# Pacing of the second-layer gathers on the GpSimd queue, and their time in the stage planner

A Trainium2 kernel in raw Bass, reviewed for correctness before it was run.

## The reference

~~~python
import numpy as np
import jax
import jax.numpy as jnp
def _softmax(x, axis=-1):
    return jax.nn.softmax(x, axis=axis)
def _gelu(x):
    return jax.nn.gelu(x, approximate=True)
def _silu(x):
    return jax.nn.silu(x)
def _sigmoid(x):
    return jax.nn.sigmoid(x)
def _layernorm(x, axis=-1, eps=1e-05):
    m = jnp.mean(x, axis=axis, keepdims=True)
    v = jnp.var(x, axis=axis, keepdims=True)
    return (x - m) / jnp.sqrt(v + eps)
def _scatter_add(tgt, idx, src, axis=0):
    return tgt.at[idx].add(src)
def _segment_sum(src, seg, n):
    return jax.ops.segment_sum(src, seg, n)
kernel_name = 'mk_adj_resnorm_d2_adj_r2_a765ba'
def setup_inputs(seed: int=0):
    np.random.seed(seed)
    _w = jnp.asarray
    def _rec_inputs():
        import jax
        import jax.numpy as jnp
        _gk = jax.random.key(seed)
        x = -0.0005207 + 1.001 * jax.random.normal(jax.random.fold_in(_gk, 1), (2048, 256), jnp.float32)
        _w = (1.0 + jnp.arange(2048, dtype=jnp.float32)) ** (-0.5)
        _w = _w / _w.mean()
        _pij = jnp.clip(0.00195312 * _w[:, None] * _w[None, :], 0.0, 1.0)
        _a = jax.random.uniform(jax.random.fold_in(_gk, 2), (2048, 2048)) < _pij
        adj = _a.astype(jnp.int32)
        return (x, adj)
    x, adj = _rec_inputs()
    def _L0_gnn_setup():
        import jax, jax.numpy as jnp
        import numpy as np
        HEAD_SIZE = 8
        QK_DIM = 256
        V_DIM = 256
        N = 2048
        ATT_DIM = QK_DIM // HEAD_SIZE
        SCALE = ATT_DIM ** (-0.5)
        NEG_FILL = jnp.float32(-9000000000000000.0)
        key = jax.random.key(seed)
        k1, k2, k3, k4 = jax.random.split(key, 4)
        x1 = jax.random.normal(k1, (N, QK_DIM), dtype=jnp.float32)
        x2 = jax.random.normal(k2, (N, QK_DIM), dtype=jnp.float32)
        v = jax.random.normal(k3, (N, V_DIM), dtype=jnp.float32)
        adj = jax.random.randint(k4, (N, N), 0, 2, dtype=jnp.int32)
        return {'x1': x1, 'x2': x2, 'v': v, 'adj': adj}
    _L0_gnn_all = _L0_gnn_setup()
    _L0_gnn_in = {k: v for k, v in _L0_gnn_all.items() if k in ('x2', 'v')}
    del _L0_gnn_all
    def _L1_gnn_setup():
        import jax, jax.numpy as jnp
        import numpy as np
        B, IN_F, OUT_F, H = (1024, 256, 256, 8)
        D = OUT_F // H
        key = jax.random.key(seed)
        ks = jax.random.split(key, 4)
        x = jax.random.normal(ks[0], (B, IN_F), dtype=jnp.float32)
        W_w = jax.random.normal(ks[1], (OUT_F, IN_F), dtype=jnp.float32) * (1.0 / np.sqrt(IN_F))
        W_b = jnp.zeros((OUT_F,), dtype=jnp.float32)
        a = jax.random.normal(ks[2], (2 * D, 1), dtype=jnp.float32) * 0.1
        adj = jax.random.randint(ks[3], (B, B), 0, 2, dtype=jnp.int32)
        return {'x': x, 'adj': adj, 'W_w': W_w, 'W_b': W_b, 'a': a}
    _L1_gnn_all = _L1_gnn_setup()
    _L1_gnn_in = {k: v for k, v in _L1_gnn_all.items() if k in ('W_w', 'W_b', 'a')}
    del _L1_gnn_all
    return {'x': x, 'adj': adj, 'L0_gnn_x2': _L0_gnn_in['x2'], 'L0_gnn_v': _L0_gnn_in['v'], 'L1_gnn_W_w': _L1_gnn_in['W_w'], 'L1_gnn_W_b': _L1_gnn_in['W_b'], 'L1_gnn_a': _L1_gnn_in['a']}
def reference(x, adj, L0_gnn_x2, L0_gnn_v, L1_gnn_W_w, L1_gnn_W_b, L1_gnn_a):
    import jax
    import jax.numpy as jnp
    def _L0_gnn_ref(x1, x2, v, adj):
        import jax, jax.numpy as jnp
        import numpy as np
        HEAD_SIZE = 8
        QK_DIM = 256
        V_DIM = 256
        N = 2048
        ATT_DIM = QK_DIM // HEAD_SIZE
        SCALE = ATT_DIM ** (-0.5)
        NEG_FILL = jnp.float32(-9000000000000000.0)
        n = x1.shape[0]
        q = x1.reshape(n, HEAD_SIZE, -1).transpose(1, 0, 2) * SCALE
        k = x2.reshape(n, HEAD_SIZE, -1).transpose(1, 0, 2)
        vv = v.reshape(n, HEAD_SIZE, -1).transpose(1, 0, 2)
        scores = jnp.einsum('hnd,hmd->hnm', q, k)
        scores = jnp.where(adj > 0, scores, NEG_FILL)
        attn = jax.nn.softmax(scores, axis=-1)
        out = jnp.einsum('hnm,hmd->hnd', attn, vv)
        return out.transpose(1, 0, 2).reshape(n, -1)
    def _L1_gnn_ref(x, adj, W_w, W_b, a):
        import jax, jax.numpy as jnp
        import numpy as np
        B, IN_F, OUT_F, H = (1024, 256, 256, 8)
        D = OUT_F // H
        Bn = x.shape[0]
        h = (x @ W_w.T + W_b).reshape(Bn, H, D)
        a_src, a_dst = (a[:D, 0], a[D:, 0])
        s_src = jnp.einsum('bhd,d->bh', h, a_src)
        s_dst = jnp.einsum('bhd,d->bh', h, a_dst)
        e = jax.nn.leaky_relu(s_src[:, None, :] + s_dst[None, :, :], negative_slope=0.2)
        e = jnp.where(adj[:, :, None] == 0, jnp.float32(-1000000000.0), e)
        attn = jax.nn.softmax(e, axis=1)
        h_prime = jnp.einsum('ijh,jhd->ihd', attn, h).reshape(Bn, H * D)
        return jax.nn.elu(h_prime)
    x = _layernorm(x + _L0_gnn_ref(x, L0_gnn_x2, L0_gnn_v, adj), axis=-1)
    x = _layernorm(x + _L1_gnn_ref(x, adj, L1_gnn_W_w, L1_gnn_W_b, L1_gnn_a), axis=-1)
    return x
_drawn_inputs = setup_inputs
def setup_inputs(seed=0):
    import zlib
    import numpy as np
    out = dict(_drawn_inputs(seed))
    spreads = {'L1_gnn_W_b': (0.0, 0.1)}
    factors = {}
    for name, (base, spread) in spreads.items():
        noise = np.random.default_rng([zlib.crc32(name.encode()), seed]).standard_normal(out[name].shape)
        drawn = base * np.exp(spread * noise) if base else spread * noise
        out[name] = jnp.asarray(drawn.astype(out[name].dtype))
    for name, factor in factors.items():
        out[name] = (out[name] * factor).astype(out[name].dtype)
    return out
~~~

## The kernel before

This version passed the check below.

Parts that the change does not touch are left out, as marked.

~~~python
from contextlib import ExitStack
import concourse.bass as bass
from concourse import mybir
F32 = mybir.dt.float32
BF16 = mybir.dt.bfloat16
I32 = mybir.dt.int32
I16 = mybir.dt.int16
ALU = mybir.AluOpType
ACT = mybir.ActivationFunctionType
AX_X = mybir.AxisListType.X
ts = bass.ts
P = 128
H = 8
SLOPE = 0.2
EPS = 1e-5
NEG0 = 9000000000000000.0
NEG1 = 1000000000.0
STEPS = (1 + 3 * H + 5, 1 + 5 * H + 8)
ELU_AT = 1 + 5 * H + 1
BIG = 2.0 ** 100
TINY = 1e-30
TOP = 8
RUN = 16
RING = (24, 44)
TURNED = 24
WEIGHTED = (3, 10)
BASE = 0x3C00
PLACES_AHEAD = 64
CHUNKS = (16, 8, 6, 5, 5, 4, 4, 4, 4, 4, 3, 3, 3, 3, 3, 3)
SEGS = (16,) + (8,) * 2 + (4,) * 7 + (2,) * 6
BIG_TILE = 0
GROUPS = ((1,), (0,), (10, 11, 12, 13), (6, 7, 8, 9), (4, 5), (2, 3), (14, 15))
KEEP = (24, 0, 16, 16, 24, 24, 16)
BIG_GROUP = 1
REACH = (32, 128, 32, 32, 32, 32, 32)
RUN_ON = 10
AHEAD = 1.5
FORESIGHT = 0.1
V_FIRST = 15
# ... lines 40 to 131 left out
class Order:
    def __init__(self):
        self.stages, self.last = {}, {}
    def put(self, engine, time, rank, stage, *after, lag=0.15, holds=None, frees=None):
        after = {a for a in after if a}
        if stage[0] in self.last:
            after.add(self.last[stage[0]])
        self.last[stage[0]] = stage
        self.stages[stage] = (engine, time, rank, after, lag, holds, frees)
    def chains(self, followers):
        open_ends = {stage: len(followers.get(stage, [])) for stage in self.stages}
        done = [stage for stage, n in open_ends.items() if n == 0]
        chain = {}
        for stage in done:
            engine, time, _, after, lag, _, _ = self.stages[stage]
            chain[stage] = time + max((chain[f] + (0.0 if self.stages[f][0] == engine else lag) for f in followers.get(stage, [])), default=0.0)
            for a in after:
                open_ends[a] -= 1
                if open_ends[a] == 0:
                    done.append(a)
        return chain
    def flat(self):
        followers, missing, ready = {}, {}, {}
        for stage, (_, _, _, after, _, _, _) in self.stages.items():
            missing[stage], ready[stage] = len(after), 0.0
            for a in after:
                followers.setdefault(a, []).append(stage)
        chain = self.chains(followers)
# ... lines 160 to 170 left out
        while len(out) < len(self.stages):
            begin, engine = min((max(engines[e], min(earliest(st) for st in some)), e) for e, some in able.items() if some)
            stage = min((st for st in able[engine] if earliest(st) <= begin), key=ranks.get)
            able[engine].remove(stage)
            _, time, _, _, lag, holds, frees = self.stages[stage]
            end = begin + time
            engines[engine], self.begins[stage], self.ends[stage] = end, begin, end
            if holds:
                free[holds] = float("inf")
            if frees:
                free[frees] = end + lag
            out.append(stage)
            for other in followers.get(stage, []):
                e = self.stages[other][0]
                ready[other] = max(ready[other], end + (0.0 if e == engine else lag))
                missing[other] -= 1
                if missing[other] == 0:
# ... lines 188 to 190 left out
def all_stages(plan):
    NG, NK, NQ = len(GROUPS), len(plan.order), plan.n_chunks
    o = Order()
    put = o.put
    parts_of = [4 if SEGS[t] > 4 else 2 for t in plan.order]
    where = [(layer, g, i) for layer in range(2) for g in range(NG) for i in range(len(plan.batches[layer, g]))]
    def last_rows(k):
        return ("rows", k, parts_of[k] - 1, parts_of[k])
    def piece(i):
        return [p for g in range(NG) for p in plan.pieces[g] if p[1] == i][0]
    def listed(q):
        g = plan.group_of_q(q)
        return ("find_big", (q - plan.q0[g]) // 4 * 4 + 3) if g == BIG_GROUP else ("find", g)
    def turned(layer, q):
        if layer:
            return ("choose", q)
        return [("copy_edges", a, m) for g in range(NG) for a, m in plan.quads[g] if a <= q < a + m][0]
    def last_pens(name, g):
        return (name, g, len(plan.pen_turns[g]) - 1)
    def scored(b):
        _, g, i = where[b]
        return ("score", 0, g, i // 2 * 2)
    def last_sums(layer, k):
        return ("sums",) + [w for w in where if w[0] == layer and k in plan.ended_in(*w)][0]
    def list_stages(g):
        n, k0, rank = len(GROUPS[g]), plan.k0[g], g - AHEAD
        for k in range(k0, k0 + n):
            big = plan.order[k] == BIG_TILE
            put("SP", 0.5, rank, ("load", k), ("sign", k - 2) if k >= 2 else None, lag=5.0)
            put("ACT", 2.1, rank - 0.2, ("sign", k), ("load", k), last_rows(k - 2) if k >= 2 else None)
            for p in range(parts_of[k]):
                time = (3.35 if big else 0.8 if parts_of[k] == 4 else 1.3) + (1.25 if p == 0 else 0.0) + (2.5 if big else (0.9 if KEEP[g] == 16 else 1.35) if p == parts_of[k] - 1 else 0.0)
                kept_free = g and not big and p == parts_of[k] - 1
                put("DVE", time, rank, ("rows", k, p, parts_of[k]), ("sign", k), ("pack", g - 1) if kept_free else None, ("check", g - 1 - (g - 1 == BIG_GROUP)) if kept_free else None)
        put("ACT", 0.4, rank - 0.2, ("count", g), ("sign", k0 + n - 1))
        put("POOL", 0.25, rank, ("filled", g), ("sign", k0 + n - 1))
        put("PE", 0.5, rank, ("prefix", g), ("sign", k0 + n - 1), listed(plan.q0[g] - 1) if g else None)
        put("DVE", 0.5, rank, ("place", g), ("prefix", g), ("count", g))
        put("DVE", 0.35 if g == BIG_GROUP else 0.6, rank, ("pack", g), ("place", g), last_rows(k0 + n - 1))
        if g != BIG_GROUP:
            put("ACT", 0.4 * n + 0.2, rank - 0.1, ("check", g), last_rows(k0 + n - 1))
        for k, i, c, m in plan.pieces[g]:
            put("ACT", 0.14 * m + 0.1, rank - 0.2, ("far", k, i, c, m), ("place", g), ("select",) + piece(i - 2) if i >= 2 else None)
            put("DVE", 0.04 * m + 0.06, rank, ("select", k, i, c, m), ("far", k, i, c, m))
        put("PE", 1.0, rank, ("move", g), ("pack", g), o.last["select"])
        put("DVE", 0.6 if g == BIG_GROUP else 1.9, rank, ("find", g), ("move", g), ("flags", g - 2) if g >= 2 else None)
        put("POOL", 0.9, rank, ("flags", g), ("find", g), last_pens("turn_pens", g - 2) if g >= 2 else None)
        for i in range(len(plan.pen_turns[g])):
            put("PE", 0.6, rank, ("turn_pens", g, i), ("flags", g), holds="pt")
            put("ACT", 0.5, rank, ("copy_pens", g, i), ("turn_pens", g, i), frees="pt")
        if g == BIG_GROUP:
            for c in range(CHUNKS[BIG_TILE]):
                put("PE", 0.85, rank, ("move_big", c), ("find", g), ("copy_big", c - 1) if c else None)
                put("ACT", 0.65, rank, ("copy_big", c), ("move_big", c), ("find_big", c - 2) if c >= 2 else None)
                put("DVE", 0.62, rank, ("find_big", c), ("copy_big", c))
    def gather_stages(layer, g):
        for q in range(plan.q0[g], plan.q0[g] + plan.C[g]):
            after = [("weigh",) + where[plan.batch_of[layer, q - RING[layer]]]] if q >= RING[layer] else []
            if layer == 0:
                after += [listed(q), ("mean_v", 3) if q >= V_FIRST else None]
            else:
                after += [("store", NK - 1), ("weigh",) + where[len(where) // 2 - 1], ("back", 1, plan.behind(q) - 1) if plan.behind(q) else None]
            put("POOL", 1.25, 100 * layer + g, ("gather", layer, q), *after, lag=2.5)
    def edge_stages(layer, g):
        n, rank = layer * NG + g, 100 * layer + g
        early = rank - (1.3 if layer else 0.3)
        b0, nb = plan.batch0[layer, g], len(plan.batches[layer, g])
        last = ("weigh",) + where[b0 + nb - 1]
        if layer == 0:
            m, k0 = len(GROUPS[g]), plan.k0[g]
            put("POOL", 0.6 * m, rank - 0.5, ("left_1", g), ("x", g), ("queries", g - 2, len(plan.batches[0, g - 2]) - 1) if g >= 2 else None)
            put("POOL", 0.6 * m, rank - 0.5, ("left_2", g), ("left_1", g))
            for i, (c0, m) in enumerate(plan.batches[0, g]):
                put("PE", 0.36 * m, rank, ("queries", g, i), ("left_2", g), ("move", g), scored(b0 + i - 2) if b0 + i >= 2 else None)
            for i in range(0, nb, 2):
                some = plan.batches[0, g][i:i + 2]
                c = some[-1][0] + some[-1][1]
                put("DVE", 0.62 * sum(m for _, m in some) + 0.05, rank, ("score", 0, g, i), ("queries", g, i + len(some) - 1), ("gather", 0, plan.q0[g] + c - 1),
                    ("turn", 0, g - 2) if g >= 2 else None)
            scores = o.last["score"]
        else:
            put("DVE", 0.65, early, ("score", 1, g), ("add_src", g), ("gather", 1, (plan.q0[g] + plan.C[g] - 1) | 1), ("turn",) + divmod(n - 2, NG))
            scores = ("score", 1, g)
        for q, m in plan.quads[g] if layer == 0 else []:
            put("PE", 0.1 * m + 0.15, rank + 0.5, ("turn_edges", q, m), ("move", g), holds="pt")
            before = ("sums",) + where[plan.batch_of[0, q + m - 1 - TURNED]] if q + m > TURNED else None
            put("ACT", 0.13 * m + 0.1, rank + 0.5, ("copy_edges", q, m), ("turn_edges", q, m), before, frees="pt")
        one_before = bank_before(plan, n)
        put("PE", 0.7, early, ("turn", layer, g), scores, one_before and ("weigh",) + where[one_before - 1], listed(NQ - 1) if n == NG - 1 else None)
        put("DVE", 2.0 if g == BIG_GROUP else 1.4, early, ("scan", layer, g), ("turn", layer, g), last_pens("copy_pens", g), ("exp",) + divmod(n - 1, NG) if n else None)
        put("ACT", 0.35, early, ("exp", layer, g), ("scan", layer, g), ("back",) + divmod(n - 1, NG) if n else None)
        put("PE", 0.5, early, ("back", layer, g), ("exp", layer, g))
        for i, (c0, m) in enumerate(plan.batches[layer, g]):
            b = b0 + i
            had = plan.place_before(b)
            put("DVE", 0.34 * m, rank - 0.1, ("weigh", layer, g, i), ("back", layer, g), ("sums",) + where[plan.reporting(had)] if had is not None else None)
            firsts = [plan.k0[g] + j for j, t in enumerate(GROUPS[g]) if c0 <= plan.c_first[t] < c0 + m]
            for k in firsts:
                before = layer * NK + k - 2
                put("ACT", 0.3, rank - 0.5, ("diagonal", layer, k), ("filled", g), (("norm" if before < NK + 1 else "norm_a"), (before - 1) % NK) if before >= 1 else None)
                free = ("norm" if before < NK else "norm_a", before % NK) if before >= 0 else None
                put("PE", 0.6, rank - 0.2, ("fill", layer, k), ("diagonal", layer, k), ("copy_mean", layer), free)
            put("PE", 0.62 * m, rank - 0.1, ("sums", layer, g, i), ("weigh", layer, g, i), turned(layer, plan.q0[g] + c0 + m - 1), *[("fill", layer, k) for k in firsts])
    def tile_stages(layer, k, rank):
        end = last_sums(layer, k)
        if layer == 0:
            put("DVE", 1.2, rank - 0.2, ("norm", k), end, ("x", plan.group_of_k(k)), ("normed", k - 4) if k >= 4 else None)
            put("ACT", 1.0, rank - 0.3, ("spread_of", k), ("norm", k), ("project", k - 2) if k >= 2 else None)
            put("POOL", 1.1 if ends_layer(k) else 1.4, rank - 0.3, ("shift", k), ("spread_of", k))
            put("DVE" if ends_layer(k) else "ACT", 0.4 if ends_layer(k) else 0.65, rank - 0.3, ("normed", k), ("shift", k))
            bank = None if k == NK - 1 else "pt"
            put("PE", 0.75, rank - 0.2, ("turn_norm", k), ("normed", k), scored(len(plan.reports) // 2 - 1) if bank is None else None, holds=bank)
            put("ACT", 0.9, rank - 0.3, ("copy_norm", k), ("turn_norm", k), ("project", k - 2) if k >= 2 else None, frees=bank)
            put("PE", 1.7 if k < 8 else 2.25, rank - 0.2, ("project", k), ("copy_norm", k), None if bank is None else ("evac", k - 1) if k else ("copy_w",))
            put("ACT", 0.7, rank - 0.3, ("evac", k), ("project", k), ("store", k - 2) if k >= 2 else None)
            put("SP", 0.5, rank - 2, ("store", k), ("evac", k), lag=2.2)
            g = plan.group_of_k(k)
            if k == plan.k0[g] + len(GROUPS[g]) - 1:
                put("POOL", 0.7, rank - 0.3, ("spread", g), ("evac", k))
        else:
            put("DVE", 0.7, rank - 0.2, ("norm_a", k), end, ("emit", k - 4) if k >= 4 else ("normed", NK - 4 + k))
            put("ACT", 0.9, rank - 0.3, ("elu", k), ("norm_a", k), ("norm_b", k - 2) if k >= 2 else None)
            put("DVE", 1.05, rank - 0.2, ("norm_b", k), ("elu", k))
# ... lines 314 to 317 left out
            put("ACT", 0.65, rank - 0.3, ("emit", k), ("refine", k // 2), ("out", k - 2) if k >= 2 else None)
            put("SP", 0.5, rank - 2, ("out", k), ("emit", k), lag=2.2)
    put("SP", 0.0, 0.0, ("v",), lag=18.0)
    put("SP", 9.5, 0.5, ("w",), ("load", 4), lag=4.0)
    put("PE", 2.2, 0.0, ("sum_w",), ("w",), ("copy_mean", 0))
    put("ACT", 0.7, 0.0, ("copy_w",), ("sum_w",))
    put("POOL", 1.7, 0.0, ("split_b",), ("copy_w",))
    for g in range(NG):
        put("SP", 0.5 if g > 1 else 0.0, g - 1.0 if g > 1 else 0.0, ("x", g), ("load", max(plan.k0[g] + len(GROUPS[g]) - 1, 5)) if g > 1 else None, lag=5.0 if g > 1 else (10.0, 12.0)[g])
    for j in range(4):
        put("PE", 3.9 if j < 3 else 2.6, 0.0, ("mean_v", j), ("v",))
# ... lines 329 to 341 left out
    for q in range(NQ):
        put("DVE", 0.14, 97, ("choose", q), ("normed", NK - 1))
    put("POOL", 1.6, 60, ("bad",), ("place", NG - 1), ("check", NG - 1))
    put("PE", 0.2, 95, ("bad_sum",), ("bad",), ("copy_mean", 1))
    put("DVE", 0.2, 95, ("needed",), ("bad_sum",))
# ... lines 347 to 359 left out
def general_pass(nc, block, x, xT, adj, kT, v, wT, w_b, a, out, sdT_dram, needed, out_stored, seen):
    N, C = x.shape
    D = C // H
    NT = N // P
    NB = N // 512
    SCALE = float(D) ** -0.5
    with ExitStack() as ctx:
        def sb(name, shape, dt=F32):
            return ctx.enter_context(nc.sbuf_tensor(name, shape, dt))
        def psum(name, shape):
            return ctx.enter_context(nc.psum_tensor(name, shape, F32))
        def sem(name):
            return ctx.enter_context(nc.semaphore(name))
# ... lines 373 to 409 left out
        S = [{n: sem(f"{n}{layer}") for n in names} for layer in range(2)]
# ... lines 411 to 634 left out
def edge_pass(nc, block, x, adj, kv, w_nat, wT, w_b, a, out, table, needed, out_stored):
    seen = {}
    N, C = x.shape
    D = C // H
    NT = N // P
    D1 = D + 1
    CV = H * D1
    CG = CV + H
    CX = CG + H
    SCALE = float(D) ** -0.5
    plan = Plan()
    NG = len(GROUPS)
    MAXG = max(len(g) for g in GROUPS)
    MAXK = max(KEEP)
    M0 = TOP * SEGS[BIG_TILE] * 2
    with ExitStack() as ctx:
        def sb(name, shape, dt=F32):
            return ctx.enter_context(nc.sbuf_tensor(name, shape, dt))
        def psum(name, shape):
            return ctx.enter_context(nc.psum_tensor(name, shape, F32))
        def sem(name):
            return ctx.enter_context(nc.semaphore(name))
# ... lines 657 to 689 left out
        vals = search_flat[:, 2 * N:3 * N].bitcast(BF16).rearrange("p (i n) -> p i n", i=2)
        far = search_flat[:, 3 * N:4 * N].bitcast(BF16).rearrange("p (i n) -> p i n", i=2)
        sign_row = sb("e_sign_row", [P, NT, 2])
        signs = sign_row[:, :, 0]
        row_of = sb("e_row_of", [P, plan.n_chunks])
        raw = sb("e_raw", [P, TOP * max(SEGS[1:])], BF16)
        raw0 = sb("e_raw0", [P, M0], BF16)
        kept = sb("e_kept", [P, MAXG, MAXK], BF16)
        slots = sb("e_slots", [P, MAXG * (MAXK + 3)])
        slot_hi = sb("e_slot_hi", [P, 2, MAXG * (MAXK + 3)], BF16)
        slot_lo = sb("e_slot_lo", [P, 2, MAXG * (MAXK + 3)], BF16)
        held = sb("e_held", [P, MAXG * MAXK])
        full8 = sb("e_full8", [P, NT])
        kth = sb("e_kth", [P, NT])
        found_n = sb("e_found_n", [P, NT])
        end = sb("e_end", [P, NT])
        filled = sb("e_filled", [P, NT])
        half = sb("e_half", [P, NT])
        middle = sb("e_middle", [P, NT])
        mid = sb("e_mid", [P, NT])
        val0 = sb("e_val0", [P, M0])
        hit0 = sb("e_hit0", [P, M0])
        count0 = sb("e_count0", [P, M0])
        rank0 = sb("e_rank0", [P, M0], BF16)
        hi0 = sb("e_hi0", [P, M0], BF16)
        lo0 = sb("e_lo0", [P, M0], BF16)
        manyb = hi0[0:3, 0:P]
        slot_e = sb("e_slot_e", [P, 2, 2 * M0])
        rel1 = sb("e_rel1", [P, 16])
        spare = hit0
        src = sb("e_src", [P, plan.n_chunks, H])
        rel = sb("e_rel", [P, 2, 16])
        rel_end = sb("e_rel_end", [P, 2, 16])
        match = sb("e_match", [P, 16 * MAXK])
        col_f = sb("e_col_f", [P, 16])
        col_i = sb("e_col_i", [P, plan.n_chunks], I32)
        flags = sb("e_flags", [P, 2, 2, 18 * H], BF16)
        sel_rows = sb("e_sel_rows", [P, plan.n_chunks * P], BF16)
        sel_edges = sb("e_sel_edges", [P, TURNED, P])
        pens = sb("e_pens", [P, plan.pens_width], BF16)
        ring = sb("e_ring", [P, RING[0], C + CV])
        ring_flat = ring[:].rearrange("p r c -> p (r c)")
        rings = [ring, ring_flat[:, 0:RING[1] * CG].rearrange("p (r c) -> p r c", c=CG)]
        v_all = ring_flat[:, RING[0] * (C + CV) - NT * CV:]
        prod = sb("e_prod", [P, 2, 2 * C])
        score = sb("e_score", [P, 2, 18, H])
        run = sb("e_run", [P, 3 * P])
        shifted = sb("e_shifted", [P, P])
        ones = shifted
        weight_t = sb("e_weight_t", [P, P])
        weighted_0 = sb("e_weighted", [P, WEIGHTED[0], 2 * CV])
        left_flat = left[:].rearrange("p a b k c -> p (a b k c)")
        weighted = [weighted_0[:, i, :] for i in range(WEIGHTED[0])] + [left_flat[:, C + i * 2 * CV:C + (i + 1) * 2 * CV] for i in range(WEIGHTED[1] - WEIGHTED[0])]
        rden = sb("e_rden", [P, H])
        y = sb("e_y", [P, 4, C])
        below_zero = left[:, 0, 0, 0, :]
        elu = prod[:, 0, :].rearrange("p (i c) -> p i c", c=C)
        y_out = prod[:, 1, :].rearrange("p (i c) -> p i c", c=C)
        xts = [sb("e_xt", [P, C]), count0]
        norms = sb("e_norms", [P, 3, 4])
        total, neg_mean, squares = norms[:, 0, :], norms[:, 1, :], norms[:, 2, :]
        var_eps = sb("e_var_eps", [P, 4])
        minus_half = sb("e_minus_half", [P, 1])
        eps = sb("e_eps", [P, 1])
        guess = sb("e_guess", [P, 4])
        guessed = sb("e_guessed", [P, 4])
        log_var = sb("e_log_var", [P, 4])
        rstd = sb("e_rstd", [P, 4])
        shift = sb("e_shift", [P, 4])
        bad = sb("e_bad", [P, 5, NT])
        bad_sum = sb("e_bad_sum", [1, 1])
        pl = psum("e_pl", [P, 512])
        pt = psum("e_pt", [P, 512])
        pq = [psum(f"e_pq{i}", [P, 512]) for i in range(2)]
        po = [psum(f"e_po{i}", [P, 512]) for i in range(2)]
        pj = psum("e_pj", [P, 512])
        pc = psum("e_pc", [P, 512])
        softmax = [pc, pl]
        S = {}
        def s(name):
            if name not in S:
                S[name] = sem("e_" + name)
            return S[name]
        ring_loaded = [sem(f"e_ring_loaded{i}") for i in range(RING[0])]
        adj_loaded = [sem(f"e_adj_loaded{i}") for i in range(2)]
        x_loaded = [sem(f"e_x_loaded{i}") for i in range(NG)]
        table_stored = [sem(f"e_table_stored{i}") for i in range(2)]
        stages = all_stages(plan)
        turns_before, src_turns_before = {}, {}
        u = u_src = 0
        for stage in stages:
            if stage[0] in ("turn_edges", "turn_pens", "turn_norm"):
                turns_before[stage], src_turns_before[stage] = u, u_src
                u += 1
            elif stage[0] == "turn_src":
                turns_before[stage], src_turns_before[stage] = u, u_src
                u_src += 1
        def turn_bank_free(eng, stage):
            at_least(eng, "turns_copied", turns_before[stage])
            at_least(eng, "src_added", src_turns_before[stage])
        def edges_turned(q):
            return [turns_before[st] for st in turns_before if st[0] == "turn_edges" and st[1] <= q < st[1] + st[2]][0]
        def pens_turned(g):
            return turns_before["turn_pens", g, len(plan.pen_turns[g]) - 1]
        def sel(q):
            return sel_rows[:, q * P:(q + 1) * P]
        def landing(layer, q):
            return ring_loaded[q % RING[0] if layer == 0 else q % RING[1] // 2]
        def arrived(eng, layer, q):
            if layer == 0:
                eng.wait_ge(landing(0, q), 16 * (q // RING[0] + 1))
            else:
                before = len([i for i in range(plan.n_chunks) if i % RING[0] == q % RING[1] // 2])
                eng.wait_ge(landing(1, q), 16 * before + 32 * (q // RING[1] + 1))
        def at_least(eng, name, n):
            if n > 0:
                eng.wait_ge(s(name), n)
        def lens(g):
            return len(GROUPS[g]), plan.k0[g], plan.q0[g], plan.C[g]
        def pens_at(g, i):
            at = plan.pens_at[g][i]
# ... lines 811 to 864 left out
                    sp.wait_ge(s("row_ready"), k + 1)
                    sp.dma_start(table[t * P:(t + 1) * P, :], hx[:, k % 2, :]).then_inc(table_stored[k % 2], 16)
                elif stage[0] == "out":
                    k = stage[1]
                    t = plan.order[k]
                    if k == NT - 1:
                        seen["sp"] = sp.value_load(needed, min_val=0, max_val=1)
                    sp.wait_ge(s("emitted"), k + 1)
                    sp.dma_start(out[t * P:(t + 1) * P, :], y_out[:, k % 2, :]).then_inc(out_stored[k % 2], 16)
        @block.gpsimd
        def _(pool):
            own = Steps(pool, s("pool_step"))
            nc.gpsimd.iota(code[:], pattern=[[1, N]], base=BASE + 1, channel_multiplier=0, allow_small_or_imprecise_dtypes=True).then_inc(s("const_ready"), 1)
            own.did(nc.gpsimd.iota(first_rows[:], pattern=[[0, 1]], base=P * plan.order[0], channel_multiplier=1))
            own.did(nc.gpsimd.memset(ident[:], 0.0))
            own.did(nc.gpsimd.memset(ones[:], 1.0))
            own.wait()
            nc.gpsimd.affine_select(out=below[:], in_=ones[:], compare_op=ALU.is_gt, fill=0.0, base=0,
                                    pattern=[[1, P]], channel_multiplier=-1).then_inc(s("const_ready"), 1)
            nc.gpsimd.affine_select(out=ident[:], in_=ident[:], compare_op=ALU.not_equal, fill=1.0, base=0,
                                    pattern=[[-1, P]], channel_multiplier=1).then_inc(s("const_ready"), 1)
            nc.gpsimd.iota(edge_at[:], pattern=[[P, 16]], base=0, channel_multiplier=1, allow_small_or_imprecise_dtypes=True).then_inc(s("const_ready"), 1)
            nc.gpsimd.iota(place_no[:], pattern=[[1, MAXK]], base=0, channel_multiplier=0, allow_small_or_imprecise_dtypes=True).then_inc(s("const_ready"), 1)
            nc.gpsimd.iota(row_no[:], pattern=[[1, P]], base=1, channel_multiplier=0, allow_small_or_imprecise_dtypes=True).then_inc(s("const_ready"), 1)
            nc.gpsimd.iota(sign_row[:, :, 1], pattern=[[0, NT]], base=1, channel_multiplier=1, allow_small_or_imprecise_dtypes=True).then_inc(s("const_ready"), 1)
            nc.gpsimd.iota(part_no[:], pattern=[[0, 1]], base=0, channel_multiplier=1, allow_small_or_imprecise_dtypes=True).then_inc(s("const_ready"), 1)
            for k, t in enumerate(plan.order):
                nc.gpsimd.memset(tile_base[:, k:k + 1], float(P * plan.c_first[t])).then_inc(s("const_ready"), 1)
            nc.gpsimd.indirect_dma_start(out=xres[:, 0, :], out_offset=None, in_=x, in_offset=bass.IndirectOffsetOnAxis(ap=first_rows[:], axis=0)).then_inc(x_loaded[0], 16)
            pool.wait_ge(s("const_ready"), 3)
            nc.gpsimd.tensor_copy(identb[:], ident[:]).then_inc(s("const_ready"), 1)
            nc.gpsimd.memset(kth[:], 0.0).then_inc(s("const_ready"), 1)
            nc.gpsimd.memset(mean_w[:], 1.0 / N).then_inc(s("const_ready"), 1)
            own.did(nc.gpsimd.memset(flags[:], 0.0))
            nc.gpsimd.memset(a_diag[:], 0.0).then_inc(s("cleared"), 1)
            nc.gpsimd.memset(w_ext[:, :, 0:CV], 0.0).then_inc(s("cleared"), 1)
            nc.gpsimd.memset(b_row[:, 0:CV], 0.0).then_inc(s("cleared"), 1)
            pool.wait_ge(s("cleared"), 3)
            nc.gpsimd.memset(b_row[:, 0:CV].rearrange("p (h e) -> p h e", e=D1)[:, :, D:D1], 1.0).then_inc(s("cleared"), 1)
            nc.gpsimd.memset(eps[:], EPS).then_inc(s("const_ready"), 1)
            nc.gpsimd.memset(minus_half[:], -0.5).then_inc(s("const_ready"), 1)
            for k, t in enumerate(plan.order):
                nc.gpsimd.memset(caps[:, k:k + 1], float(P * CHUNKS[t] + BASE) + 0.75).then_inc(s("const_ready"), 1)
            for stage in stages:
                if stage[0] == "gather":
                    _, layer, q = stage
                    if q >= RING[layer]:
                        pool.wait_ge(s("weighted_ready"), plan.batch_of[layer, q - RING[layer]] + 1)
                    if layer == 0:
                        pool.wait_ge(s("found"), plan.found_by(q))
                        if q >= V_FIRST:
                            pool.wait_ge(s("mean_summed"), 1)
                    elif q == 0:
                        for i in range(2):
                            pool.wait_ge(table_stored[i], 16 * (NT // 2))
                        pool.wait_ge(s("weighted_ready"), plan.batch0[1, 0])
                    if layer and plan.behind(q) > plan.behind(q - 1):
                        pool.wait_ge(s("weight_turned"), NG + plan.behind(q))
                    nc.gpsimd.indirect_dma_start(out=rings[layer][:, q % RING[layer], :], out_offset=None, in_=kv if layer == 0 else table,
                                                 in_offset=bass.IndirectOffsetOnAxis(ap=col_i[:, q:q + 1], axis=0)).then_inc(landing(layer, q), 16)
                elif stage[0] == "left_1":
                    g = stage[1]
                    n, k0, _, _ = lens(g)
                    pool.wait_ge(x_loaded[g], 16)
                    if g >= 2:
                        pool.wait_ge(s("queries_moved"), plan.batch0[0, g - 1])
                    own.did(nc.gpsimd.tensor_tensor(left[:, g % 2, 0, 0:n, :], xres[:, k0:k0 + n, :], upper(xres[:, k0:k0 + n, :]), ALU.subtract))
                    own.wait()
                elif stage[0] == "left_2":
                    g = stage[1]
                    n, k0, _, _ = lens(g)
                    nc.gpsimd.tensor_tensor(left[:, g % 2, 1, 0:n, :], left[:, g % 2, 0, 0:n, :], upper(left[:, g % 2, 0, 0:n, :]), ALU.subtract).then_inc(s("parts_ready"), 1)
                elif stage[0] == "shift":
                    k = stage[1]
                    one = slice(k % 4, k % 4 + 1)
                    pool.wait_ge(s("var_ready"), k + 1)
                    at_least(pool, "normed", k - 3)
                    own.did(nc.gpsimd.tensor_scalar(var_eps[:, one], squares[:, one], 1.0 / C, EPS, ALU.mult, ALU.add))
                    own.wait()
                    if ends_layer(k):
                        nc.gpsimd.tensor_tensor(rstd[:, one], var_eps[:, one], minus_half[:], ALU.pow).then_inc(s("shift_ready"), 1)
                        continue
                    own.did(nc.gpsimd.tensor_tensor(rstd[:, one], var_eps[:, one], minus_half[:], ALU.pow))
                    own.wait()
                    nc.gpsimd.tensor_tensor(shift[:, one], neg_mean[:, one], rstd[:, one], ALU.mult).then_inc(s("shift_ready"), 1)
                elif stage[0] == "split_b":
                    pool.wait_ge(s("w_ready"), 3)
                    own.did(nc.gpsimd.tensor_scalar(less[:, 0:1], part_no[0:3, :], 0.5, -1.0, ALU.is_gt, ALU.mult))
                    own.did(nc.gpsimd.tensor_scalar(less[:, 1:2], part_no[0:3, :], 1.5, -1.0, ALU.is_gt, ALU.mult))
                    own.did(nc.gpsimd.memset(onesb, 1.0))
                    for j in range(2):
                        own.did(nc.gpsimd.tensor_copy(b_parts, b_row[:]))
                        own.wait()
                        own.did(nc.gpsimd.tensor_scalar(b_less, b_parts, less[:, j:j + 1], None, ALU.mult))
                        own.wait()
                        own.did(nc.gpsimd.tensor_tensor(b_row[:], b_row[:], b_less, ALU.add))
                        own.wait()
                    nc.gpsimd.tensor_copy(b_parts, b_row[:]).then_inc(s("bias_split"), 1)
                elif stage[0] == "filled":
                    g = stage[1]
                    n, k0, _, _ = lens(g)
                    pool.wait_ge(s("sgn_ready"), k0 + n)
                    nc.gpsimd.tensor_scalar(filled[:, k0:k0 + n], signs[:, k0:k0 + n], 0.0, TINY, ALU.is_equal, ALU.max).then_inc(s("filled_ready"), 1)
                elif stage[0] == "flags":
                    g = stage[1]
                    C_g = plan.C[g]
                    pool.wait_ge(s("list_read"), g + 1)
                    pool.wait_ge(s("const_ready"), N_LIST)
                    if g >= 2:
                        pool.wait_ge(s("edges_turned"), pens_turned(g - 2) + 1)
                    own.wait()
                    rels = rel[:, g % 2, 0:C_g].unsqueeze(2).to_broadcast([P, C_g, H])
                    ends = rel_end[:, g % 2, 0:C_g].unsqueeze(2).to_broadcast([P, C_g, H])
                    to = [flags[:, g % 2, i, H:(C_g + 1) * H].rearrange("p (c h) -> p c h", h=H) for i in range(2)]
                    own.did(nc.gpsimd.tensor_scalar(to[0], rels, 0.0, -BIG, ALU.is_equal, ALU.mult))
                    nc.gpsimd.tensor_scalar(to[1], ends, -1.0, -BIG, ALU.is_equal, ALU.mult).then_inc(s("flags_ready"), 1)
                elif stage[0] == "bad":
                    pool.wait_ge(s("mid_ready"), NG)
                    pool.wait_ge(s("kept_checked"), NG - 1)
                    pool.wait_ge(s("const_ready"), N_CONST)
                    own.wait()
# ... lines 986 to 1004 left out
        def _(act):
            own = Steps(act, s("act_step"))
            nc.scalar.preload_act_table_set("natural_log_exp_and_others")
            for stage in stages:
# ... lines 1009 to 1020 left out
                elif stage[0] == "check":
                    g = stage[1]
                    n, k0, _, _ = lens(g)
                    K = KEEP[g]
# ... lines 1025 to 1046 left out
                elif stage[0] == "copy_pens":
                    g, i = stage[1:3]
                    CH = plan.C[g] * H
# ... lines 1050 to 1068 left out
                elif stage[0] == "exp":
                    _, layer, g = stage
                    n = layer * NG + g
                    CH = plan.C[g] * H
# ... lines 1073 to 1138 left out
        def _(pe):
            for stage in stages:
# ... lines 1141 to 1149 left out
                elif stage[0] == "move":
                    g = stage[1]
                    n, k0, q0, C_g = lens(g)
                    W = width(g)
# ... lines 1154 to 1172 left out
                elif stage[0] == "turn_pens":
                    g, i = stage[1:3]
                    CH, X = plan.C[g] * H, REACH[g]
# ... lines 1176 to 1243 left out
                elif stage[0] == "turn":
                    _, layer, g = stage
                    n = layer * NG + g
                    CH = plan.C[g] * H
# ... lines 1248 to 1254 left out
                elif stage[0] == "back":
                    _, layer, g = stage
                    n = layer * NG + g
                    CH = plan.C[g] * H
# ... lines 1259 to 1315 left out
        def _(dve):
# ... lines 1317 to 1330 left out
            for stage in stages:
# ... lines 1332 to 1397 left out
                elif stage[0] == "place":
                    g = stage[1]
                    n, k0, _, _ = lens(g)
                    K, W = width(g) - 3, width(g)
# ... lines 1402 to 1416 left out
                elif stage[0] == "pack":
                    g = stage[1]
                    n, k0, _, _ = lens(g)
                    K, W = width(g) - 3, width(g)
# ... lines 1421 to 1430 left out
                elif stage[0] == "find":
# ... lines 1432 to 1444 left out
                    else:
                        K, W = KEEP[g], width(g)
# ... lines 1447 to 1513 left out
                elif stage[0] == "scan":
                    _, layer, g = stage
                    n = layer * NG + g
                    CH, X = plan.C[g] * H, REACH[g]
# ... lines 1518 to 1612 left out
N_BELOW = 2
N_LIST = 26
N_CONST = 45
def resnorm_gnn(nc, x, xT, adj, kv, kT, v, w_nat, wT, w_b, a, out, table, sdT_dram):
    with nc.sbuf_tensor("needed", [1, 1], I32) as needed:
        with nc.semaphore("out_stored_even") as even, nc.semaphore("out_stored_odd") as odd:
# ... lines 1619 to 1621 left out
def kernel(x, adj, L0_gnn_x2, L0_gnn_v, L1_gnn_W_w, L1_gnn_W_b, L1_gnn_a):
# ... lines 1623 to 1634 left out
    for name, arr in laid_out.items():
        arr = np.ascontiguousarray(arr)
        arrays[f"in_{name}"] = arr
        args.append(nc.dram_tensor(f"in_{name}", arr.shape, mybir.dt.from_np(arr.dtype), kind="ExternalInput").ap())
    N, C = x.shape
    args.append(nc.dram_tensor("out_0", x.shape, F32, kind="ExternalOutput").ap())
    args.append(nc.dram_tensor("table", (N, C + 2 * H), F32, kind="Internal").ap())
    args.append(nc.dram_tensor("sdT_dram", (H, N), F32, kind="Internal").ap())
# ... lines 1643 to 1645 left out
~~~

## The change

The second layer's row gathers are issued back to back from GpSimd. This version spaces them out by following each one with a short GpSimd fill of a dedicated 128-column scratch tile, `spacing`. The planner's cost for a layer-1 gather rises from 1.25 to 1.5 so that the static stage order reflects the slower issue rate. The data path and the results are meant to stay the same.

~~~diff
--- before.py
+++ after.py
@@ -249,9 +249,9 @@
             if layer == 0:
                 after += [listed(q), ("mean_v", 3) if q >= V_FIRST else None]
             else:
                 after += [("store", NK - 1), ("weigh",) + where[len(where) // 2 - 1], ("back", 1, plan.behind(q) - 1) if plan.behind(q) else None]
-            put("POOL", 1.25, 100 * layer + g, ("gather", layer, q), *after, lag=2.5)
+            put("POOL", (1.25, 1.5)[layer], 100 * layer + g, ("gather", layer, q), *after, lag=2.5)
     def edge_stages(layer, g):
         n, rank = layer * NG + g, 100 * layer + g
         early = rank - (1.3 if layer else 0.3)
         b0, nb = plan.batch0[layer, g], len(plan.batches[layer, g])
@@ -746,8 +746,9 @@
         elu = prod[:, 0, :].rearrange("p (i c) -> p i c", c=C)
         y_out = prod[:, 1, :].rearrange("p (i c) -> p i c", c=C)
         xts = [sb("e_xt", [P, C]), count0]
         norms = sb("e_norms", [P, 3, 4])
+        spacing = sb("e_spacing", [P, P])
         total, neg_mean, squares = norms[:, 0, :], norms[:, 1, :], norms[:, 2, :]
         var_eps = sb("e_var_eps", [P, 4])
         minus_half = sb("e_minus_half", [P, 1])
         eps = sb("e_eps", [P, 1])
@@ -921,8 +922,10 @@
                     if layer and plan.behind(q) > plan.behind(q - 1):
                         pool.wait_ge(s("weight_turned"), NG + plan.behind(q))
                     nc.gpsimd.indirect_dma_start(out=rings[layer][:, q % RING[layer], :], out_offset=None, in_=kv if layer == 0 else table,
                                                  in_offset=bass.IndirectOffsetOnAxis(ap=col_i[:, q:q + 1], axis=0)).then_inc(landing(layer, q), 16)
+                    if layer:
+                        nc.gpsimd.memset(spacing[:], 0.0)
                 elif stage[0] == "left_1":
                     g = stage[1]
                     n, k0, _, _ = lens(g)
                     pool.wait_ge(x_loaded[g], 16)
~~~

## The check

The check is the build for the chip, then a run in the instruction-level simulator with its race detector on. The run must end, and the outputs must be finite and agree with the reference within bounds. The ways it can end:

A. it passes
B. a data race: two accesses to the same memory (SBUF, PSUM or DRAM) that nothing orders, a PSUM bank conflict among them
C. a semaphore race: a wait that different increments can meet, or an increment or clear that is not ordered with a wait and can change what the wait sees
D. deadlock or hang: instructions wait on each other for ever, whether the build finds the cycle, the simulator stops, or the run times out
E. NaN or inf turns up in an output or on the way
F. wrong values: finite, but they differ from the reference by more than the check allows
G. a read of memory that was never written or still holds another tile's data, or an access out of bounds
H. the build refuses the kernel: no space, an operand or instruction that the hardware rules do not allow, or a check of the builder such as low-precision accumulation
I. the chip stops the program with an error

## The review, before the run

**The new buffer `spacing`.** Its only writer is the added `nc.gpsimd.memset(spacing[:], 0.0)`, and nothing reads it, so no value can change. The open question is write against write.

The memset sits in the gather branch under `if layer:`, so it runs once for every layer-1 chunk. `CHUNKS` sums to 78, which gives up to 78 fills of the same `[P, P]` bytes. None carries `.then_inc` and none goes through `own.did`, and only waits and a gather stand between two fills, so before the next fill no semaphore ever records that a fill has completed.

Three waits of the gather branch stand ahead of a fill:
- `weighted_ready` once `q >= RING[1]` (44);
- `weight_turned` when `plan.behind(q)` rises;
- the table waits at `q == 0`, ahead of the first fill.

All three count work on other engines or DMAs, and none of that work depends on a fill. The gather between two fills signals `landing(layer, q)`, which also says nothing about the fill. Only the program order of the Pool queue separates fill q from fill q+1.

**Is program order enough here?** On silicon it probably is. Each Q7 core serves its own 16 partitions in order, and every fill writes the same value. The Trainium skill's GPSIMD Engine Reference, however, says that completion gates only those who wait on the instruction's semaphore and does not hold back the next Pool instruction.

The surrounding code treats Pool's own overlapping writes as needing a wait:
- `b_row[:, 0:CV]` is cleared, then `pool.wait_ge(s("cleared"), 3)` comes before a second memset puts ones into part of it. No read of that region lies between, so this is a pure write-after-write wait.
- `own.did(nc.gpsimd.memset(flags[:], 0.0))` is followed in the `flags` stage by `own.wait()` before `flags` is written again. The inputs there come from DVE under `list_read`.
- `split_b` and `shift` wait after each dependent step.

The new fills are the only visible Pool writes that repeat over the same bytes with no completion edge. A detector that needs a semaphore edge between overlapping writes would report the second fill. One that accepts in-order writes on one engine would not, and no visible line settles which rule applies. This place deserves the least trust.

**Space.** `spacing` takes 128 × 4 = 512 bytes per partition out of about 208 KiB usable. Visible large tiles:
- `ring`: 24 × 520 × 4 = 49,920 bytes;
- `sel_rows`: 19,968 bytes;
- `sel_edges`: 12,288 bytes;
- the searched area: at least 32 KiB.

`left` and `xres` are probably 16 KiB each. A rough total is near 197 KB of 213 KB, with some declarations hidden. The many aliases (`ones = shifted`, `manyb` in `hi0`, `count0` in `xts`) show that space was short, so a refusal is possible but not likely.

**Ring and gather semaphores.** The DMA, its destination slot and its 16-count are untouched. `arrived` still waits for `16 * before + 32 * (q // RING[1] + 1)` on the paired slot semaphore. Safe.

**Planner.** `(1.25, 1.5)[layer]` can reorder layer-1 stages. Every engine walks the same `stages` list, `after` keeps dependencies, and `self.last` keeps stages of one name in sequence. `turns_before` and `src_turns_before` are recomputed from the new order. The `pt` bank keeps its `holds`/`frees` pairs and `turn_bank_free`. A new deadlock or bank conflict is unlikely.

**Pool's own counters.** The fill does not touch `pool_step`, `const_ready` or `cleared`, so no existing count shifts. An uncounted instruction cannot satisfy a wait early.

**Operand rules and numerics.** This is a plain fp32 SBUF memset on 128 partitions, with no PSUM operand, no new read and no arithmetic on live data.

**End of the kernel.** The last fill has no waiter, but `spacing` has no reader.

Chances: A 0.31, B 0.57, C 0.01, D 0.02, E 0.005, F 0.01, G 0.01, H 0.06, I 0.005.

Forecast: B

## The result

The version failed with a data race.

~~~text
RaceCondition: Single-core race (core 0)
WRITE(e_spacing) without proper synchronization with prior op WRITE(e_spacing) which is Pool instruction #252, but this WRITE is only synchronized with Pool instructions through #249.
Prior Instruction I-935 :  PL Memset out=[dt.float32@e_spacing_set:[[128, 128], [1, 128]]] mode=Const constant=0 
Current Instruction I-939 :  PL Memset out=[dt.float32@e_spacing_set:[[128, 128], [1, 128]]] mode=Const constant=0 
~~~

## The repair

A later version passed the same check. Against the failing version:

~~~diff
--- before.py
+++ after.py
@@ -918,19 +918,20 @@
                     elif q == 0:
                         for i in range(2):
                             pool.wait_ge(table_stored[i], 16 * (NT // 2))
                         pool.wait_ge(s("weighted_ready"), plan.batch0[1, 0])
                     if layer and plan.behind(q) > plan.behind(q - 1):
                         pool.wait_ge(s("weight_turned"), NG + plan.behind(q))
                     nc.gpsimd.indirect_dma_start(out=rings[layer][:, q % RING[layer], :], out_offset=None, in_=kv if layer == 0 else table,
                                                  in_offset=bass.IndirectOffsetOnAxis(ap=col_i[:, q:q + 1], axis=0)).then_inc(landing(layer, q), 16)
                     if layer:
-                        nc.gpsimd.memset(spacing[:], 0.0)
+                        own.wait()
+                        own.did(nc.gpsimd.memset(spacing[:], 0.0))
                 elif stage[0] == "left_1":
                     g = stage[1]
                     n, k0, _, _ = lens(g)
                     pool.wait_ge(x_loaded[g], 16)
                     if g >= 2:
                         pool.wait_ge(s("queries_moved"), plan.batch0[0, g - 1])
                     own.did(nc.gpsimd.tensor_tensor(left[:, g % 2, 0, 0:n, :], xres[:, k0:k0 + n, :], upper(xres[:, k0:k0 + n, :]), ALU.subtract))
                     own.wait()
                 elif stage[0] == "left_2":
~~~

## Why

**The fault.** The change adds one scratch tile and one writer for it. `spacing = sb("e_spacing", [P, P])` is a single buffer. The added `nc.gpsimd.memset(spacing[:], 0.0)` fills all of it after every layer-1 gather. `CHUNKS` sums to 78, so up to 78 fills write the same 512 bytes per partition.

The fill has no `.then_inc` and is not passed to `own.did`. With only waits and a gather between two fills, no semaphore therefore records that it has finished, and no wait on the fill itself is possible, before Pool writes the tile again.

**How the message comes about.**
1. One trip issues its gather, and then the fill that the tool names I-935, Pool instruction #252.
2. A later trip issues its gather and reaches the fill I-939.
3. For layer 1, the waits in the gather branch are on `weighted_ready`, `table_stored` and `weight_turned`. They count the work of other engines or DMAs.
4. The gather's own `.then_inc(landing(layer, q), 16)` signals that the rows have landed. It does not signal the fill.
5. By whatever waits Pool has passed at that point, the detector knows Pool instructions to be complete only "through #249". Since 249 is less than 252, the earlier fill may still be writing, and the tool reports WRITE against WRITE on `e_spacing`.

Both printed access patterns are `[[128, 128], [1, 128]]`, the whole tile each time, so the overlap is complete. The detector does not take the program order of the Pool queue as ordering, and it does not excuse two writes of the same constant.

**The repair.** Two lines replace the bare memset, and each needs the other:
- `own.did(nc.gpsimd.memset(spacing[:], 0.0))` makes the fill one of Pool's counted steps, on the semaphore given in `Steps(pool, s("pool_step"))`.
- `own.wait()`, placed before it, makes Pool wait for its earlier counted steps. From the second fill on, these include the fill before.

With `own.did` alone, the completion would be counted but nothing would wait for it at this place. With `own.wait()` alone, the wait would be on counted steps issued before the fills, since the fills would still be missing from the count. Neither half was run by itself. The body of `Steps` is left out above, so this reading rests on how the rest of the code uses it, such as `own.did(nc.gpsimd.memset(ident[:], 0.0))` followed later by `own.wait()` before `ident` is written again.

The repair creates a real completion order between fills, so it removes the race rather than hiding it. The data were never at stake, because nothing reads `spacing`.

**What has nothing to do with it.** The failing version and the repaired one share the planner line `put("POOL", (1.25, 1.5)[layer], ...)` and the allocation of `spacing`. Both stayed in the version that passed, so neither the stage order nor SBUF space was the cause. The gather, its ring slot and its count of 16 are also unchanged.

**Not settled.** The output does not say which trips I-935 and I-939 belong to, or which wait gave Pool its knowledge through #249. It does not show whether some later pairs of fills were ordered by chance through other waits. Dropping the fill would also remove the race. What the added wait costs in time is not shown.

## On a chip

Harm on a chip is unlikely: every fill writes zeros to the same bytes, and nothing in the code reads `spacing`, so any overlap leaves the same contents. The Trainium skill's GPSIMD Engine Reference adds that each core serves its own 16 partitions and starts an instruction after finishing its share of the one before. No run on a chip is shown, so this rests on the code and that page.

## The review in hindsight

The review named the fault and the letter. The step that decided it was to look for a completion signal on the new write ("no semaphore ever records that a fill has completed") and then to list the waits between two fills and show that each counts something else.

The second support was the code's own habit. `pool.wait_ge(s("cleared"), 3)` stands between two Pool memsets of overlapping parts of `b_row`, with no read between them. That told how this code treats write after write on one engine.

The review kept 0.31 for a pass because "no visible line settles which rule applies". That caution was fair, since the detector's rule is not printed in the kernel, although the `b_row` wait pointed clearly to the stricter one.

The space estimate leaned on guesses for hidden tiles and was marked as such. The repaired version keeps the allocation and passed.

## What to carry to other kernels

When an instruction is added only for its timing, check its output like any other: a scratch tile in SBUF written on every trip needs a completion edge between one write and the next, even on one engine, with equal values and no reader. Look for an increment that shows the write complete, such as one on the write itself, and for a wait on that increment before the next write, or for an explicit drain; waits on other engines' semaphores, or on a DMA issued just before, need not cover it. In a file with a helper for an engine's own steps, an instruction that bypasses the helper deserves the first look.
